# A change to a kernel

A Trainium2 kernel in raw Bass. Each change is traced through the code before it is run; then its result is given, and at the end why.

## The inputs

The reference program's inputs, by name, type and shape:

~~~text
x: float32 [32, 32, 256]
cond_2048: float32 [32, 256]
L0_cond_W_ih: float32 [256, 768]
L0_cond_W_hh: float32 [256, 768]
L0_cond_b_ih: float32 [768]
L0_cond_b_hh: float32 [768]
L0_ffn_w_router: float32 [256, 128]
L0_ffn_w_gate: float32 [256, 1024]
L0_ffn_w_up: float32 [256, 1024]
L0_ffn_w_down: float32 [128, 256]
L0_ffn_amplitudes: float32 [128, 8, 2]
L0_ffn_expert_scale: float32 [128]
L0_ffn_shared_w_gate: float32 [256, 256]
L0_ffn_shared_w_up: float32 [256, 256]
L0_ffn_shared_w_down: float32 [256, 256]
~~~

## The kernel

This version passes the check below. Parts that the changes do not touch are left out, as marked.

~~~python
from contextlib import ExitStack
import concourse.bass as bass
from concourse import mybir
F32 = mybir.dt.float32
F32R = mybir.dt.float32r
BF16 = mybir.dt.bfloat16
ALU = mybir.AluOpType
ACT = mybir.ActivationFunctionType
B, T, D = 32, 32, 256
P = 128
Q = 32
NJ = P // Q
FJ = D // NJ
KB = D // P
TC = P // B
NC = T // TC
E, K, I = 128, 8, 128
TOPK, EPS = 4, 1e-8
UW = 256
NU = K * I // UW + 1
ROUTER = 2 * UW * NU
WCOLS = ROUTER + E
RING = 2
NB = 3
LOWEST, HIGHEST = -3.0e38, 3.0e38
FIRST = 2
HN, R, Z, IN = 0, FJ, 2 * FJ, 3 * FJ
HALF = 3 * FJ
GI = 2 * HALF + FJ
WARM = 40
def build(nc, x, cond, w_ih, w_hh, b_ih, b_hh, w_router, w_gate, w_up, w_down, amplitudes, expert_scale,
          sw_gate, sw_up, sw_down, out):
    with ExitStack() as ctx:
        def sb(name, shape, dt=F32):
            return ctx.enter_context(nc.sbuf_tensor(name, shape, dt))
        def bank(name):
            return ctx.enter_context(nc.psum_tensor(name, [P, 512], F32))
        def sem(name):
            return ctx.enter_context(nc.semaphore(name))
        whh = sb("whh", [P, KB, 3 * D])
        wih = sb("wih", [P, KB, 3 * D])
        wraw = sb("wraw", [P, KB, WCOLS])
        whi = sb("whi", [P, KB, ROUTER], F32R)
        wlo = sb("wlo", [P, KB, ROUTER], F32R)
        wrouter = sb("wrouter", [P, KB, 2, E], F32R)
        draw = sb("draw", [P, 3, D])
        dhi_w = sb("dhi_w", [P, 3, D], F32R)
        dlo_w = sb("dlo_w", [P, 3, D], F32R)
# ... lines 49 to 68 left out
        xj = sb("xj", [P, T, FJ])
        xT = sb("xT", [P, T, FJ])
        xtok = sb("xtok", [P, NC, D])
        h0 = sb("h0", [P, FJ])
# ... lines 73 to 77 left out
        hT0 = sb("hT0", [P, FJ])
# ... lines 79 to 81 left out
        hhalf = sb("hhalf", [P, FJ])
# ... lines 83 to 113 left out
        unit_bank = [bank(f"unit{n}") for n in range(NB)]
# ... lines 115 to 118 left out
        LOGITS, EMT, COEF = slice(0, 2 * E), slice(2 * E, 3 * E), slice(3 * E, 3 * E + K)
        last_turned, last_down = gates[1], gates[0]
        ld_bias = sem("ld_bias")
        ld_wih = sem("ld_wih")
        ld_whh = sem("ld_whh")
        ld_h0 = sem("ld_h0")
        ld_x0 = sem("ld_x0")
        ld_x1 = sem("ld_x1")
        ld_x2 = sem("ld_x2")
        ld_xtok = sem("ld_xtok")
        ld_mix = sem("ld_mix")
        ld_unit = [sem(f"ld_unit{u}") for u in range(NU)]
        ld_router = sem("ld_router")
        ld_down = sem("ld_down")
        const_ready = sem("const_ready")
# ... lines 134 to 150 left out
        x_turned = sem("x_turned")
        w_hi = sem("w_hi")
        w_lo = sem("w_lo")
        gates_ready = sem("gates_ready")
        rz_ready = sem("rz_ready")
        m_ready = sem("m_ready")
        pre_ready = sem("pre_ready")
# ... lines 158 to 160 left out
        hT_ready = sem("hT_ready")
        hhalf_ready = sem("hhalf_ready")
# ... lines 163 to 181 left out
        stored = [sem("stored0"), sem("stored1")]
        TOPK_STEPS = 7
        SPLITS = NU + 2
        LAST = NC - 1
        block = ctx.enter_context(nc.Block())
        def rows(w, s):
            return w.rearrange("(j s c) n -> s j c n", j=NJ, s=KB)[s]
        def gi_slot(n, a):
            early = {(FIRST, 0): (0, 1), (FIRST, 1): (0, 2), (FIRST + 1, 0): (0, 3), (FIRST + 1, 1): (1, 0)}
            return early.get((n, a), (n - 2, a))
        def gi_index(n, a):
            return 2 * (n - FIRST) + a
        def gi_due(c, k):
            return [(n, a) for n in range(FIRST, NC) for a in range(2) if gi_slot(n, a) == (c, k)]
        def x_due(c, k):
            early = {FIRST: (0, 0), FIRST + 1: (0, 2)}
            return [n for n in range(FIRST, NC) if early.get(n, (n - 3, 3)) == (c, k)]
        def after(c, k):
            return (c, k - 1) if k else (c - 1, TC - 1)
        def unit_order(p):
            return list(range(NU)) if p < NC - 1 else [NU - 1] + list(range(NU - 1))
        @block.sync
        def _(sp):
            def load_x(t0, t1, loaded):
                for j in range(NJ):
                    sp.dma_start(xj[Q * j:Q * (j + 1), t0:t1, :], x[:, t0:t1, FJ * j:FJ * (j + 1)])\
                        .then_inc(loaded, 16)
            load_x(0, 2 * TC, ld_x0)
            for s in range(KB):
                sp.dma_start(wih[:, s, :], rows(w_ih, s)).then_inc(ld_wih, 16)
            for s in range(KB):
                sp.dma_start(whh[:, s, 0:D], rows(w_hh, s)[:, :, 2 * D:3 * D]).then_inc(ld_whh, 16)
                sp.dma_start(whh[:, s, D:3 * D], rows(w_hh, s)[:, :, 0:2 * D]).then_inc(ld_whh, 16)
            load_x(2 * TC, 4 * TC, ld_x1)
            for s in range(KB):
                sp.dma_start(wraw[:, s, ROUTER:WCOLS], rows(w_router, s)).then_inc(ld_router, 16)
            for u in range(NU):
                g, up, at = (w_gate, w_up, UW * u) if u < NU - 1 else (sw_gate, sw_up, 0)
                c0 = 2 * UW * u
                for s in range(KB):
                    sp.dma_start(wraw[:, s, c0:c0 + UW], rows(g, s)[:, :, at:at + UW]).then_inc(ld_unit[u], 16)
                    sp.dma_start(wraw[:, s, c0 + UW:c0 + 2 * UW], rows(up, s)[:, :, at:at + UW])\
                        .then_inc(ld_unit[u], 16)
            load_x(4 * TC, T, ld_x2)
            sp.dma_start(draw[:, 0, :], w_down).then_inc(ld_down, 16)
            sp.dma_start(draw[:, 1:3, :], sw_down.rearrange("(s p) n -> p s n", p=P)).then_inc(ld_down, 16)
            for t in range(TC):
                sp.dma_start(xtok[Q * t:Q * (t + 1), :, :],
                             x.rearrange("b (c t) d -> t b c d", t=TC)[t]).then_inc(ld_xtok, 16)
            def relayout(n):
                sp.wait_ge(gi_lo, gi_index(n, 1) + 1)
                if n == FIRST:
                    sp.wait_ge(bias_tok_ready, 6)
                if n >= FIRST + RING:
                    sp.wait_ge(pre_ready, TC * (n - RING + 1))
                for j in range(NJ):
                    sp.dma_start(gi[Q * j:Q * (j + 1), n % RING].bitcast(F32), gi_halves[:, n % 2, j].bitcast(F32))\
                        .then_inc(gi_loaded[n % RING], 16)
            def store(p):
                sp.wait_ge(out_ready, p + 1)
                sp.dma_start(out.rearrange("b (c t) d -> c t b d", t=TC)[p], ot[:, p % 2, :]).then_inc(stored[p % 2], 16)
            relayout(FIRST)
            relayout(FIRST + 1)
            for p in range(NC):
                if FIRST + 2 + p < NC:
                    relayout(FIRST + 2 + p)
                store(p)
            for parity in range(2):
                sp.wait_ge(stored[parity], 16 * (NC // 2))
        @block.gpsimd
        def _(pool):
# ... lines 253 to 272 left out
            def halves(t):
                c, k = t // TC, t % TC
                pool.wait_ge(hT_ready, t + 2)
                if k == 0 and c >= 2:
                    pool.wait_ge(unit_ready, NU * (c - 1))
                pool.tensor_copy(hThi[:, c % 2, :, k, :], hT[:, c % 2, :, k, :]).then_inc(hThi_ready, 1)
                pool.wait_ge(hThi_ready, t + 1)
                pool.tensor_tensor(hTlo[:, c % 2, :, k, :], hT[:, c % 2, :, k, :],
                                   hThi[:, c % 2, :, k, :].bitcast(F32), ALU.subtract).then_inc(hTlo_ready, 1)
            def mix_basis(p):
                pool.wait_ge(coef_ready, p + 1)
                pool.wait_ge(q_ready, NU * p + NU - 1)
                pool.tensor_tensor(qc[:, :].rearrange("p (k i) -> p k i", k=K),
                                   q[:, p % 2, :].rearrange("p (k i) -> p k i", k=K),
                                   coef[:, p % 2, :].rearrange("p (k o) -> p k o", o=1).to_broadcast([P, K, I]),
                                   ALU.mult).then_inc(pool_mix, 1)
                pool.wait_ge(pool_mix, 4 * p + 1)
                pool.tensor_tensor(half[:, :], qc[:, 0:4 * I], qc[:, 4 * I:8 * I], ALU.add).then_inc(pool_mix, 1)
                pool.wait_ge(pool_mix, 4 * p + 2)
                pool.tensor_tensor(quarter[:, :], half[:, 0:2 * I], half[:, 2 * I:4 * I], ALU.add)\
                    .then_inc(pool_mix, 1)
                pool.wait_ge(pool_mix, 4 * p + 3)
                if p >= 1:
                    pool.wait_ge(turned_ready, p)
                pool.tensor_tensor(mixed[:, :], quarter[:, 0:I], quarter[:, I:2 * I], ALU.add)\
                    .then_inc(pool_mix, 1)
            def lo_x(n):
                pool.wait_ge(xhi_ready, n - FIRST + 1)
                pool.tensor_tensor(x_lo[:, n % 2].rearrange("p s b t -> p t s b"),
                                   xT[:, TC * n:TC * (n + 1), :].rearrange("p t (s b) -> p t s b", s=KB),
                                   x_hi[:, n % 2].bitcast(F32).rearrange("p s b t -> p t s b"),
                                   ALU.subtract).then_inc(xlo_ready, 1)
            def lo_gi(n, a):
                pool.wait_ge(gi_hi, gi_index(n, a) + 1)
                part = gi_halves[:, n % 2, 2 * a:2 * a + 2]
                pool.tensor_tensor(part[:, :, HALF + R:HALF + IN], part[:, :, HALF + R:HALF + IN].bitcast(F32),
                                   part[:, :, R:IN].bitcast(F32), ALU.subtract).then_inc(gi_lo, 1)
            def lo_bias():
                for n in range(2):
                    pool.wait_ge(bias_tok_ready, 4)
                    pool.tensor_tensor(gi_halves[:, n, :, HALF:HALF + FJ], bias_tok[:, :, HN:HN + FJ],
                                       gi_halves[:, n, :, HN:HN + FJ].bitcast(F32), ALU.subtract)\
                        .then_inc(bias_tok_ready, 1)
# ... lines 316 to 318 left out
            for c in range(NC):
                for k in range(TC):
# ... lines 321 to 324 left out
                        lo_gi(n, a)
                    for n in x_due(c, k):
                        lo_x(n)
                    if k == 0 and c >= 2:
                        mix_basis(c - 2)
            mix_basis(LAST - 1)
            scaled = q[:, LAST % 2, :]
# ... lines 332 to 338 left out
        def _(act):
            for name, dst in ((b_ih, bi4), (b_hh, bh4)):
                act.dma_start(dst[:, :, :], name.rearrange("(g j c) -> j g c", g=3, j=NJ)).then_inc(ld_bias, 16)
            act.dma_start(h0[:, :], cond.rearrange("b (j c) -> j b c", j=NJ)).then_inc(ld_h0, 16)
            act.wait_ge(const_ready, 16)
            act.activation(ident_r[:, :], ident[:, :], ACT.Copy).then_inc(ident_ready, 1)
            act.wait_ge(ld_wih, 16 * KB)
            act.activation(wih_hi[:, :, :], wih[:, :, :], ACT.Copy).then_inc(wih_split, 1)
            def hi_x(n):
                act.wait_ge(x_turned, max(2, n - 1))
                if n >= FIRST + 2:
                    act.wait_ge(gi_psum, gi_index(n - 2, 1) + 1)
                act.activation(x_hi[:, n % 2].rearrange("p s b t -> p t s b"),
                               xT[:, TC * n:TC * (n + 1), :].rearrange("p t (s b) -> p t s b", s=KB),
                               ACT.Copy).then_inc(xhi_ready, 1)
            act.dma_start(amp[:, :, :], amplitudes).then_inc(ld_mix, 16)
            act.dma_start(scale_e[:, :], expert_scale.rearrange("(e o) -> e o", o=1)).then_inc(ld_mix, 16)
            def hi_gi(n, a):
                act.wait_ge(gi_biased, gi_index(n, a) + 1)
                part = gi_halves[:, n % 2, 2 * a:2 * a + 2]
                act.activation(part[:, :, R:IN], part[:, :, HALF + R:HALF + IN].bitcast(F32), ACT.Copy)\
                    .then_inc(gi_hi, 1)
            def copy_bias_tok():
                act.wait_ge(bias_tok_psum, 1)
                for a in range(2):
                    act.activation(bias_tok[:, 2 * a:2 * a + 2, :], gi_bank[a][:, :].rearrange("p (j n) -> p j n", j=2),
                                   ACT.Copy).then_inc(bias_tok_ready, 1)
                act.wait_ge(bias_tok_ready, 2)
                for n in range(2):
                    act.activation(gi_halves[:, n, :, HN:HN + FJ], bias_tok[:, :, HN:HN + FJ], ACT.Copy)\
                        .then_inc(bias_tok_ready, 1)
            def tanh_rz(t):
                act.wait_ge(gates_ready, t + 1)
                act.activation(trz[:, :], gates[t % 2][:, R:R + 2 * FJ], ACT.Tanh, scale=0.5).then_inc(rz_ready, 1)
                act.wait_ge(rz_ready, t + 1)
                act.activation(sc_mul[:, :, 1], trz[:, FJ:2 * FJ], ACT.Copy, bias=0.5, scale=-0.5)\
                    .then_inc(omz_ready, 1)
            def tanh_n(t):
                act.wait_ge(pre_ready, t + 1)
                act.activation(sc_add[:, :, 0], pre[:, :], ACT.Tanh).then_inc(n_ready, 1)
            def hi_router():
                act.wait_ge(ld_router, 16 * KB)
                act.activation(wrouter[:, :, 0, :], wraw[:, :, ROUTER:WCOLS], ACT.Copy).then_inc(w_hi, 1)
            def hi_unit(u):
                act.wait_ge(ld_unit[u], 16 * 2 * KB)
                cols = slice(2 * UW * u, 2 * UW * (u + 1))
                act.activation(whi[:, :, cols], wraw[:, :, cols], ACT.Copy).then_inc(w_hi, 1)
            def hi_down():
                act.wait_ge(ld_down, 32)
                act.activation(dhi_w[:, :, :], draw[:, :, :], ACT.Copy).then_inc(w_hi, 1)
            def tanh_gate(n):
                act.wait_ge(unit_ready, n + 1)
                if n >= 2:
                    act.wait_ge(p1_ready, n - 1)
                act.activation(th[:, n % 2, :], unit_bank[n % NB][:, 0:UW], ACT.Tanh, scale=0.5)\
                    .then_inc(th_ready, 1)
            def softmax_exp(p):
                act.wait_ge(topk_step, TOPK_STEPS * p + 3)
                act.activation(ex[:, :], lx[:, 0:E], ACT.Exp, bias=negmax[:, :], accum_out=exsum[:, :])\
                    .then_inc(ex_ready, 1)
            def copy_emT(p):
                act.wait_ge(emT_turned, p + 1)
                act.activation(emT[:, :], route[:, EMT], ACT.Copy).then_inc(emT_ready, 1)
            def hi_turned(p, source, parts, step):
                act.wait_ge(turned_ready, step)
                if p >= 2:
                    act.wait_ge(down_ready, p - 1)
                act.activation(dhi[:, p % 2, parts, :], source[:, 0:3 * P].rearrange("p (a b) -> p a b", a=3)[:, parts],
                               ACT.Copy).then_inc(dhi_ready, 1)
            def slot(c, k):
# ... lines 409 to 418 left out
                elif k == 0:
                    if p >= 1:
                        tanh_gate(NU * p - 1)
                    softmax_exp(p)
                elif k == 1:
                    tanh_gate(NU * p)
                elif k == 2:
# ... lines 426 to 429 left out
                elif k == 3:
                    tanh_gate(NU * p + 2)
                    tanh_gate(NU * p + 3)
                if c == 1:
                    if k < TC - 1:
                        hi_unit(2 + k)
                    else:
                        hi_down()
                for n, a in gi_due(*after(c, k)):
                    hi_gi(n, a)
                for n in x_due(c, k):
# ... lines 441 to 459 left out
        def _(pe):
            def x_part(t):
                g = gates[t % 2]
                for j in range(NJ):
                    which, bias = (pick4[:, j, :], bsum[:, 0, :]) if t == 0 else \
                        (pick[0:2 * Q + NJ, j, :], bias3[0:2 * Q + NJ, :])
                    pe.matmul(g[Q * j:Q * (j + 1), 0:4 * FJ], which, bias,
                              start=True, stop=False, skip_group_check=True)
                for s in range(KB):
                    for j in range(NJ):
                        pe.matmul(g[Q * j:Q * (j + 1), R:4 * FJ], xT[:, t, B * s:B * (s + 1)],
                                  wih[:, s, :].rearrange("p (g j c) -> p j g c", g=3, j=NJ)[:, j],
                                  start=False, stop=False, skip_group_check=True)
            def gi_part(n, a):
# ... lines 474 to 480 left out
                if a == 0:
                    pe.wait_ge(xlo_ready, n - FIRST + 1)
                c = gi_slot(n, a)[0]
                if c >= 3:
# ... lines 485 to 492 left out
            def bias_for_tokens():
                pe.wait_ge(bias_step, 11)
                for j in range(NJ):
                    last = pe.matmul(gi_bank[j // 2][:, 4 * FJ * (j % 2):4 * FJ * (j % 2 + 1)],
                                     pick_tok[0:2 * Q + NJ, j, :], bias3[0:2 * Q + NJ, :], start=True, stop=True)
                last.then_inc(bias_tok_psum, 1)
            def inject(t):
                n = t // TC
                if t % TC == 0:
                    pe.wait_ge(gi_loaded[n % RING], 16 * NJ * ((n - FIRST) // RING + 1))
                for a in range(2):
                    pe.matmul(gates[t % 2][:, 0:HALF], ident_r[:, :], gi[:, n % RING, t % TC, HALF * a:HALF * (a + 1)],
                              start=(a == 0), stop=False, skip_group_check=True)
            def h_part(t):
                pe.wait_ge(hT_ready, t + 1)
                g = gates[t % 2]
                for s in range(KB):
                    for j in range(NJ):
                        st = hT0[:, B * s:B * (s + 1)] if t == 0 else hT[:, (t - 1) // TC % 2, s, (t - 1) % TC, :]
                        last = pe.matmul(g[Q * j:Q * (j + 1), HN:HN + 3 * FJ], st,
                                         whh[:, s, :].rearrange("p (g j c) -> p j g c", g=3, j=NJ)[:, j],
                                         start=False, stop=(s == KB - 1), skip_group_check=True)
                last.then_inc(gates_ready, 1)
            def three(dst, p, cols, blocks):
                for s in blocks:
                    for n, (st, w) in enumerate(((hThi, whi), (hThi, wlo), (hTlo, whi))):
                        last = pe.matmul(dst, st[:, p % 2, s, :, :].rearrange("p t b -> p (t b)"), w[:, s, cols],
                                         start=(s == 0 and n == 0), stop=(s == KB - 1 and n == 2))
                return last
            def logits(p):
                pe.wait_ge(hTlo_ready, TC * (p + 1))
                if p == 0:
                    pe.wait_ge(w_lo, 1)
                else:
                    pe.wait_ge(coef_ready, p)
                for s in range(KB):
                    pe.matmul(route[:, LOGITS], hThi[:, p % 2, s, :, :].rearrange("p t b -> p (t b)"),
                              wrouter[:, s, :, :].rearrange("p a e -> p (a e)"),
                              start=(s == 0), stop=False, skip_group_check=True)
                for s in range(KB):
                    last = pe.matmul(route[:, 0:E], hTlo[:, p % 2, s, :, :].rearrange("p t b -> p (t b)"),
                                     wrouter[:, s, 0, :], start=False, stop=(s == KB - 1), skip_group_check=True)
                last.then_inc(logits_ready, 1)
            def unit(n, blocks):
                p = n // NU
                u = unit_order(p)[n % NU]
                if p == 0:
                    pe.wait_ge(w_lo, u + 2)
                if n >= NB and 0 in blocks:
                    pe.wait_ge(q_ready, n - NB + 1)
                last = three(unit_bank[n % NB][:, :], p, slice(2 * UW * u, 2 * UW * (u + 1)), blocks)
                if KB - 1 in blocks:
                    last.then_inc(unit_ready, 1)
            def turn_em(p):
                pe.wait_ge(topk_step, TOPK_STEPS * p + 5)
                pe.transpose(route[:, EMT], em[:, :], ident[:, :]).then_inc(emT_turned, 1)
            def coefficients(p):
                if p == 0:
                    pe.wait_ge(mix_step, 6)
                pe.wait_ge(emT_ready, p + 1)
                pe.matmul(route[:, COEF], emT[:, :], mix[:, :], start=True, stop=True).then_inc(coef_psum, 1)
            def turn_hidden(p):
                pe.wait_ge(q_ready, NU * (p + 1))
                pe.wait_ge(pool_mix, 4 * (p + 1))
                n = p + 4
                if n < NC:
                    pe.wait_ge(gi_biased, gi_index(n, 0) + 1)
                if p >= 1:
                    pe.wait_ge(dlo_ready, p)
                pe.transpose(turned[:, 0:P], mixed[:, :], ident[:, :])
                pe.transpose(turned[:, P:2 * P], shared[:, p % 2, 0:P], ident[:, :])
                pe.transpose(turned[:, 2 * P:3 * P], shared[:, p % 2, P:2 * P], ident[:, :]).then_inc(turned_ready, 1)
            def project(p):
                n = p + 4
                if n < NC:
                    pe.wait_ge(gi_biased, gi_index(n, 1) + 1)
                if p == 0:
                    pe.wait_ge(w_lo, SPLITS)
                pe.wait_ge(dlo_ready, p + (1 if p < LAST - 1 else 2))
                if p >= 1:
                    pe.wait_ge(out_ready, p)
                for a in range(3):
                    for n, (st, w) in enumerate(((dhi, dhi_w), (dhi, dlo_w), (dlo, dhi_w))):
                        last = pe.matmul(down[:, 0:D], st[:, p % 2, a, :], w[:, a, :],
                                         start=(a == 0 and n == 0), stop=(a == 2 and n == 2))
                last.then_inc(down_ready, 1)
            def last_shared_turned():
                pe.wait_ge(q_ready, NU * LAST + 1)
                for a in range(1, 3):
                    last = pe.transpose(last_turned[:, P * a:P * (a + 1)], shared[:, LAST % 2, P * (a - 1):P * a],
                                        ident[:, :])
                last.then_inc(turned_ready, 1)
            def last_shared_projected():
                pe.wait_ge(dlo_ready, LAST)
                for a in range(1, 3):
                    for n, (st, w) in enumerate(((dhi, dhi_w), (dhi, dlo_w), (dlo, dhi_w))):
                        pe.matmul(last_down[:, 0:D], st[:, LAST % 2, a, :], w[:, a, :],
                                  start=(a == 1 and n == 0), stop=False, skip_group_check=True)
# ... lines 591 to 632 left out
            pe.wait_ge(const_ready, 2)
            pe.wait_ge(bias_step, 3)
            pe.wait_ge(x_turned, 1)
            pe.wait_ge(ld_wih, 16 * KB)
            x_part(0)
            pe.wait_ge(ident_ready, 1)
            pe.wait_ge(bias_step, 11)
            pe.wait_ge(ld_whh, 16 * 2 * KB)
            for c in range(NC):
                for k in range(TC):
                    t = TC * c + k
# ... lines 644 to 666 left out
        def _(dve):
# ... lines 668 to 672 left out
            dve.tensor_copy(bsum[:, 0, IN:IN + FJ], bi4[:, 2, :]).then_inc(bias_step, 1)
            dve.wait_ge(bias_step, 3)
            dve.wait_ge(const_ready, 9)
            for a in range(3):
                dve.tensor_copy(bpart[:, a, :], bsum[:, a, :]).then_inc(bias_step, 1)
                dve.wait_ge(bias_step, 4 + 3 * a)
                dve.tensor_copy(bias3[Q * a:Q * a + NJ, :], bpart[:, a, :]).then_inc(bias_step, 1)
                if a < 2:
                    dve.tensor_tensor(bsum[:, a + 1, :], bsum[:, a, :], bpart[:, a, :], ALU.subtract)\
                        .then_inc(bias_step, 1)
                    dve.wait_ge(bias_step, 6 + 3 * a)
            dve.wait_ge(ld_x0, 16 * NJ)
            dve.transpose(xT[:, 0:2 * TC, :].rearrange("p t f -> p (t f)"),
                          xj[:, 0:2 * TC, :].rearrange("p t f -> p (t f)")).then_inc(x_turned, 1)
            dve.wait_ge(ld_h0, 16)
            dve.transpose(hT0[:, :], h0[:, :]).then_inc(hT_ready, 1)
            dve.tensor_scalar(hhalf[:, :], h0[:, :], 0.5, None, ALU.mult).then_inc(hhalf_ready, 1)
            dve.wait_ge(wih_split, 1)
            dve.tensor_tensor(wih_lo[:, 0, :], wih[:, 0, :], wih_hi[:, 0, :].bitcast(F32), ALU.subtract)\
                .then_inc(wih_split, 1)
            def gru_step(t):
# ... lines 694 to 696 left out
                dve.scalar_tensor_tensor(out=m[:, :], in0=trz[:, 0:FJ], scalar=1.0, in1=g[:, HN:HN + FJ],
                                         op0=ALU.add, op1=ALU.mult).then_inc(m_ready, 1)
                dve.wait_ge(m_ready, t + 1)
                share = g[:, IN:IN + FJ] if c < FIRST else gi[:, c % RING, k, 2 * HALF:GI].bitcast(F32)
# ... lines 701 to 707 left out
                dve.tensor_tensor_scan(sc_out[:, :, :].rearrange("p f a -> p (f a)"),
                                       sc_mul[:, :, :].rearrange("p f a -> p (f a)"),
                                       sc_add[:, :, :].rearrange("p f a -> p (f a)"),
                                       0.0, ALU.mult, ALU.add).then_inc(h_ready, 1)
                dve.wait_ge(h_ready, t + 1)
                if k == 0 and c >= 2:
                    dve.wait_ge(hTlo_ready, TC * (c - 1))
                dve.transpose(hT[:, c % 2, :, k, :], sc_out[:, :, 1]).then_inc(hT_ready, 1)
                dve.tensor_scalar(hhalf[:, :], sc_out[:, :, 1], 0.5, None, ALU.mult).then_inc(hhalf_ready, 1)
            def turn_x(t0, t1, loaded):
                dve.wait_ge(loaded, 16 * NJ)
                dve.transpose(xT[:, t0:t1, :].rearrange("p t f -> p (t f)"),
                              xj[:, t0:t1, :].rearrange("p t f -> p (t f)")).then_inc(x_turned, 1)
            def lo_router():
                dve.wait_ge(w_hi, 1)
                dve.tensor_tensor(wrouter[:, :, 1, :], wraw[:, :, ROUTER:WCOLS],
                                  wrouter[:, :, 0, :].bitcast(F32), ALU.subtract).then_inc(w_lo, 1)
            def lo_unit(u):
                dve.wait_ge(w_hi, u + 2)
                cols = slice(2 * UW * u, 2 * UW * (u + 1))
                dve.tensor_tensor(wlo[:, :, cols], wraw[:, :, cols], whi[:, :, cols].bitcast(F32), ALU.subtract)\
                    .then_inc(w_lo, 1)
            def lo_down():
                dve.wait_ge(w_hi, SPLITS)
                dve.tensor_tensor(dlo_w[:, :, :], draw[:, :, :], dhi_w[:, :, :].bitcast(F32), ALU.subtract)\
                    .then_inc(w_lo, 1)
            def mixing_table():
                dve.wait_ge(ld_mix, 32)
                dve.tensor_tensor(amp2[:, :, :], amp[:, :, :], amp[:, :, :], ALU.mult).then_inc(mix_step, 1)
                dve.wait_ge(mix_step, 1)
                dve.tensor_tensor(pk[:, :], amp2[:, :, 0], amp2[:, :, 1], ALU.add).then_inc(mix_step, 1)
                dve.wait_ge(mix_step, 2)
                dve.tensor_reduce(psum_k[:, :], pk[:, :], mybir.AxisListType.X, ALU.add).then_inc(mix_step, 1)
                dve.wait_ge(mix_step, 3)
                dve.tensor_scalar(prec[:, :], psum_k[:, :], EPS, None, ALU.add).then_inc(mix_step, 1)
                dve.wait_ge(mix_step, 4)
                dve.reciprocal(prec[:, :], prec[:, :]).then_inc(mix_step, 1)
                dve.wait_ge(mix_step, 5)
                dve.tensor_scalar(mix[:, :], pk[:, :], prec[:, :], scale_e[:, :], ALU.mult, ALU.mult)\
                    .then_inc(mix_step, 1)
            def gated_p1(n):
                dve.wait_ge(th_ready, n + 1)
                if n >= 2:
                    dve.wait_ge(q_ready, n - 1)
                dve.scalar_tensor_tensor(out=p1[:, n % 2, :], in0=th[:, n % 2, :], scalar=1.0,
                                         in1=unit_bank[n % NB][:, 0:UW], op0=ALU.add, op1=ALU.mult)\
                    .then_inc(p1_ready, 1)
            def gated_q(n):
                p = n // NU
                u = unit_order(p)[n % NU]
                dve.wait_ge(p1_ready, n + 1)
                if n % NU == 0 and p >= 2:
                    dve.wait_ge(pool_mix, 4 * (p - 2) + 1)
                dst = q[:, p % 2, UW * u:UW * (u + 1)] if u < NU - 1 else shared[:, p % 2, :]
                dve.scalar_tensor_tensor(out=dst, in0=p1[:, n % 2, :], scalar=0.5, in1=unit_bank[n % NB][:, UW:2 * UW],
                                         op0=ALU.mult, op1=ALU.mult).then_inc(q_ready, 1)
# ... lines 764 to 776 left out
            def bias_gi(n, a):
                i = gi_index(n, a)
                dve.wait_ge(gi_psum, i + 1)
                if n >= FIRST + 2 and a == 0:
                    dve.wait_ge(gi_loaded[n % RING], 16 * NJ * ((n - FIRST) // RING))
                dve.tensor_tensor(gi_halves[:, n % 2, 2 * a:2 * a + 2, HALF + R:GI].bitcast(F32),
                                  gi_bank[a][:, :].rearrange("p (j n) -> p j n", j=2)[:, :, R:4 * FJ],
                                  bias_tok[:, 2 * a:2 * a + 2, R:4 * FJ], ALU.add).then_inc(gi_biased, 1)
            def copy_logits(p):
                dve.wait_ge(logits_ready, p + 1)
                dve.tensor_reduce(lx[:, 0:E], route[:, LOGITS].rearrange("p (a e) -> p e a", a=2), mybir.AxisListType.X,
                                  ALU.add).then_inc(lx_ready, 1)
            def topk_max(p):
                dve.wait_ge(lx_ready, p + 1)
                dve.max(v8[:, :], lx[:, 0:E]).then_inc(topk_step, 1)
            def topk_keys(p):
                dve.wait_ge(topk_step, TOPK_STEPS * p + 1)
                dve.tensor_scalar(negmax[:, :], v8[:, 0:1], -1.0, None, ALU.mult).then_inc(topk_step, 1)
                dve.tensor_copy(keys[:, 0:TOPK], v8[:, 0:TOPK]).then_inc(topk_step, 1)
            def topk_mark(p):
                dve.wait_ge(topk_step, TOPK_STEPS * p + 3)
                dve.match_replace(out=marked[:, :], in_to_replace=keys[:, :], in_values=lx[:, :],
                                  imm_value=HIGHEST).then_inc(topk_step, 1)
            def topk_em(p):
                dve.wait_ge(topk_step, TOPK_STEPS * p + 4)
                dve.wait_ge(ex_ready, p + 1)
                dve.scalar_tensor_tensor(out=em[:, :], in0=marked[:, 0:E], scalar=HIGHEST, in1=ex[:, :],
                                         op0=ALU.is_equal, op1=ALU.mult, accum_out=sum4[:, :]).then_inc(topk_step, 1)
            def topk_den(p):
                dve.wait_ge(topk_step, TOPK_STEPS * p + 5)
                dve.scalar_tensor_tensor(out=den[:, :], in0=exsum[:, :], scalar=EPS, in1=sum4[:, :],
                                         op0=ALU.mult, op1=ALU.add).then_inc(topk_step, 1)
            def topk_rec(p):
                dve.wait_ge(topk_step, TOPK_STEPS * p + 6)
                dve.reciprocal(rec[:, :], den[:, :]).then_inc(topk_step, 1)
            def scale_coefficients(p):
                dve.wait_ge(topk_step, TOPK_STEPS * (p + 1))
                dve.wait_ge(coef_psum, p + 1)
                dve.tensor_scalar(coef[:, p % 2, :], route[:, COEF], rec[:, :], 0.5 if p == LAST else 1.0,
                                  ALU.mult, ALU.mult).then_inc(coef_ready, 1)
            def lo_turned(p, source, parts, step):
                dve.wait_ge(dhi_ready, step)
                dve.tensor_tensor(dlo[:, p % 2, parts, :], source[:, 0:3 * P].rearrange("p (a b) -> p a b", a=3)[:, parts],
                                  dhi[:, p % 2, parts, :].bitcast(F32), ALU.subtract).then_inc(dlo_ready, 1)
            def residual(p, source):
                dve.wait_ge(down_ready, p + 1)
                if p == 0:
                    dve.wait_ge(ld_xtok, 16 * TC)
                if p >= 2:
                    dve.wait_ge(stored[p % 2], 16 * (p // 2))
                dve.tensor_tensor(ot[:, p % 2, :], source[:, 0:D], xtok[:, p, :], ALU.add).then_inc(out_ready, 1)
            def slot(c, k):
                p = c - 1
                for n, a in gi_due(*after(c, k)):
                    bias_gi(n, a)
                if c == 0:
                    if k == 0:
                        turn_x(2 * TC, 4 * TC, ld_x1)
                    if k == 1:
                        lo_router()
                        mixing_table()
                    if k == 2:
                        lo_unit(0)
# ... lines 840 to 866 left out
                    gated_q(NU * p + 3)
                    if p >= 1:
                        residual(p - 1, down)
                if c == 1:
                    if k < TC - 1:
                        lo_unit(2 + k)
                    else:
                        lo_down()
                for n in x_due(c, k):
                    if n >= FIRST + 2:
                        turn_x(TC * n, TC * (n + 1), ld_x2)
# ... lines 878 to 904 left out
_INS = ['x', 'cond_2048', 'L0_cond_W_ih', 'L0_cond_W_hh', 'L0_cond_b_ih', 'L0_cond_b_hh', 'L0_ffn_w_router',
        'L0_ffn_w_gate', 'L0_ffn_w_up', 'L0_ffn_w_down', 'L0_ffn_amplitudes', 'L0_ffn_expert_scale',
        'L0_ffn_shared_w_gate', 'L0_ffn_shared_w_up', 'L0_ffn_shared_w_down']
_OUT = ((B, T, D), 'float32')
def kernel(**inputs):
# ... lines 910 to 915 left out
    for name in _INS:
        a = _np.ascontiguousarray(inputs[name])
        arrays[f"in_{name}_dram"] = a
        args.append(nc.dram_tensor(f"in_{name}_dram", a.shape, _mybir.dt.from_np(a.dtype), kind="ExternalInput").ap())
    shape, dtype = _OUT
    out = nc.dram_tensor("out_0_dram", shape, _mybir.dt.from_np(_np.dtype(dtype)), kind="ExternalOutput").ap()
# ... lines 922 to 925 left out
~~~

## The check

Each version is built for the chip and then run in the instruction-level simulator with its race detector on. The run must end, and the outputs must be finite and agree with the reference within bounds. A version can fail by a data race, a semaphore race, a deadlock, NaN or inf, wrong values, a read of memory that it has not written, or a refusal by the build. The simulator fills memory that was never written with NaN and refuses most reads of bytes that still belong to an earlier tile.

## Change 1, to the kernel above

~~~diff
--- before.py
+++ after.py
@@ -18,8 +18,6 @@
 TOPK, EPS = 4, 1e-8
 UW = 256
 NU = K * I // UW + 1
-ROUTER = 2 * UW * NU
-WCOLS = ROUTER + E
 RING = 2
 NB = 3
 LOWEST, HIGHEST = -3.0e38, 3.0e38
@@ -39,9 +37,10 @@
             return ctx.enter_context(nc.semaphore(name))
         whh = sb("whh", [P, KB, 3 * D])
         wih = sb("wih", [P, KB, 3 * D])
-        wraw = sb("wraw", [P, KB, WCOLS])
-        whi = sb("whi", [P, KB, ROUTER], F32R)
-        wlo = sb("wlo", [P, KB, ROUTER], F32R)
+        wraw = sb("wraw", [P, KB, 2, UW * NU])
+        whi = sb("whi", [P, KB, 2, UW * NU], F32R)
+        wlo = sb("wlo", [P, KB, 2, UW * NU], F32R)
+        rraw = sb("rraw", [P, KB, E])
         wrouter = sb("wrouter", [P, KB, 2, E], F32R)
         draw = sb("draw", [P, 3, D])
         dhi_w = sb("dhi_w", [P, 3, D], F32R)
@@ -119,15 +118,16 @@
         LOGITS, EMT, COEF = slice(0, 2 * E), slice(2 * E, 3 * E), slice(3 * E, 3 * E + K)
         last_turned, last_down = gates[1], gates[0]
         ld_bias = sem("ld_bias")
-        ld_wih = sem("ld_wih")
-        ld_whh = sem("ld_whh")
+        ld_wih = [sem(f"ld_wih{s}") for s in range(KB)]
+        ld_whh = [sem(f"ld_whh{s}") for s in range(KB)]
         ld_h0 = sem("ld_h0")
         ld_x0 = sem("ld_x0")
         ld_x1 = sem("ld_x1")
         ld_x2 = sem("ld_x2")
         ld_xtok = sem("ld_xtok")
         ld_mix = sem("ld_mix")
-        ld_unit = [sem(f"ld_unit{u}") for u in range(NU)]
+        ld_routed = sem("ld_routed")
+        ld_shared = sem("ld_shared")
         ld_router = sem("ld_router")
         ld_down = sem("ld_down")
         const_ready = sem("const_ready")
@@ -151,6 +151,7 @@
         x_turned = sem("x_turned")
         w_hi = sem("w_hi")
         w_lo = sem("w_lo")
+        w_lo_late = sem("w_lo_late")
         gates_ready = sem("gates_ready")
         rz_ready = sem("rz_ready")
         m_ready = sem("m_ready")
@@ -182,12 +183,13 @@
         stored = [sem("stored0"), sem("stored1")]
         TOPK_STEPS = 7
         SPLITS = NU + 2
+        EARLY_UNITS = 2
         LAST = NC - 1
         block = ctx.enter_context(nc.Block())
         def rows(w, s):
             return w.rearrange("(j s c) n -> s j c n", j=NJ, s=KB)[s]
         def gi_slot(n, a):
-            early = {(FIRST, 0): (0, 1), (FIRST, 1): (0, 2), (FIRST + 1, 0): (0, 3), (FIRST + 1, 1): (1, 0)}
+            early = {(FIRST, 0): (0, 1), (FIRST, 1): (0, 2), (FIRST + 1, 0): (0, 3), (FIRST + 1, 1): (1, 3)}
             return early.get((n, a), (n - 2, a))
         def gi_index(n, a):
             return 2 * (n - FIRST) + a
@@ -200,29 +202,25 @@
             return (c, k - 1) if k else (c - 1, TC - 1)
         def unit_order(p):
             return list(range(NU)) if p < NC - 1 else [NU - 1] + list(range(NU - 1))
+        def load_x(queue, t0, t1, loaded):
+            for j in range(NJ):
+                queue.dma_start(xj[Q * j:Q * (j + 1), t0:t1, :], x[:, t0:t1, FJ * j:FJ * (j + 1)]).then_inc(loaded, 16)
         @block.sync
         def _(sp):
-            def load_x(t0, t1, loaded):
-                for j in range(NJ):
-                    sp.dma_start(xj[Q * j:Q * (j + 1), t0:t1, :], x[:, t0:t1, FJ * j:FJ * (j + 1)])\
-                        .then_inc(loaded, 16)
-            load_x(0, 2 * TC, ld_x0)
             for s in range(KB):
-                sp.dma_start(wih[:, s, :], rows(w_ih, s)).then_inc(ld_wih, 16)
+                sp.dma_start(wih[:, s, :], rows(w_ih, s)).then_inc(ld_wih[s], 16)
             for s in range(KB):
-                sp.dma_start(whh[:, s, 0:D], rows(w_hh, s)[:, :, 2 * D:3 * D]).then_inc(ld_whh, 16)
-                sp.dma_start(whh[:, s, D:3 * D], rows(w_hh, s)[:, :, 0:2 * D]).then_inc(ld_whh, 16)
-            load_x(2 * TC, 4 * TC, ld_x1)
+                sp.dma_start(whh[:, s, 0:D], rows(w_hh, s)[:, :, 2 * D:3 * D]).then_inc(ld_whh[s], 16)
+                sp.dma_start(whh[:, s, D:3 * D], rows(w_hh, s)[:, :, 0:2 * D]).then_inc(ld_whh[s], 16)
+            load_x(sp, TC, 4 * TC, ld_x1)
             for s in range(KB):
-                sp.dma_start(wraw[:, s, ROUTER:WCOLS], rows(w_router, s)).then_inc(ld_router, 16)
-            for u in range(NU):
-                g, up, at = (w_gate, w_up, UW * u) if u < NU - 1 else (sw_gate, sw_up, 0)
-                c0 = 2 * UW * u
+                sp.dma_start(rraw[:, s, :], rows(w_router, s)).then_inc(ld_router, 16)
+            for g, up, loaded, c0, c1 in ((w_gate, w_up, ld_routed, 0, K * I),
+                                          (sw_gate, sw_up, ld_shared, K * I, K * I + 2 * I)):
                 for s in range(KB):
-                    sp.dma_start(wraw[:, s, c0:c0 + UW], rows(g, s)[:, :, at:at + UW]).then_inc(ld_unit[u], 16)
-                    sp.dma_start(wraw[:, s, c0 + UW:c0 + 2 * UW], rows(up, s)[:, :, at:at + UW])\
-                        .then_inc(ld_unit[u], 16)
-            load_x(4 * TC, T, ld_x2)
+                    sp.dma_start(wraw[:, s, 0, c0:c1], rows(g, s)).then_inc(loaded, 16)
+                    sp.dma_start(wraw[:, s, 1, c0:c1], rows(up, s)).then_inc(loaded, 16)
+            load_x(sp, 4 * TC, T, ld_x2)
             sp.dma_start(draw[:, 0, :], w_down).then_inc(ld_down, 16)
             sp.dma_start(draw[:, 1:3, :], sw_down.rearrange("(s p) n -> p s n", p=P)).then_inc(ld_down, 16)
             for t in range(TC):
@@ -296,6 +294,16 @@
                     pool.wait_ge(turned_ready, p)
                 pool.tensor_tensor(mixed[:, :], quarter[:, 0:I], quarter[:, I:2 * I], ALU.add)\
                     .then_inc(pool_mix, 1)
+            def lo_unit(u):
+                pool.wait_ge(w_hi, u + 2)
+                cols = slice(UW * u, UW * (u + 1))
+                for s in range(KB):
+                    pool.tensor_tensor(wlo[:, s, :, cols], wraw[:, s, :, cols], whi[:, s, :, cols].bitcast(F32),
+                                       ALU.subtract).then_inc(w_lo_late, 1)
+            def lo_down():
+                pool.wait_ge(w_hi, SPLITS)
+                pool.tensor_tensor(dlo_w[:, :, :], draw[:, :, :], dhi_w[:, :, :].bitcast(F32), ALU.subtract)\
+                    .then_inc(w_lo_late, 1)
             def lo_x(n):
                 pool.wait_ge(xhi_ready, n - FIRST + 1)
                 pool.tensor_tensor(x_lo[:, n % 2].rearrange("p s b t -> p t s b"),
@@ -325,6 +333,14 @@
                         lo_gi(n, a)
                     for n in x_due(c, k):
                         lo_x(n)
+                    if c == 1:
+                        if k == 0:
+                            lo_unit(2)
+                            lo_unit(3)
+                        if k == 1:
+                            lo_unit(4)
+                        if k == 3:
+                            lo_down()
                     if k == 0 and c >= 2:
                         mix_basis(c - 2)
             mix_basis(LAST - 1)
@@ -339,13 +355,15 @@
         def _(act):
             for name, dst in ((b_ih, bi4), (b_hh, bh4)):
                 act.dma_start(dst[:, :, :], name.rearrange("(g j c) -> j g c", g=3, j=NJ)).then_inc(ld_bias, 16)
+            load_x(act, 0, TC, ld_x0)
             act.dma_start(h0[:, :], cond.rearrange("b (j c) -> j b c", j=NJ)).then_inc(ld_h0, 16)
             act.wait_ge(const_ready, 16)
             act.activation(ident_r[:, :], ident[:, :], ACT.Copy).then_inc(ident_ready, 1)
-            act.wait_ge(ld_wih, 16 * KB)
+            for s in range(KB):
+                act.wait_ge(ld_wih[s], 16)
             act.activation(wih_hi[:, :, :], wih[:, :, :], ACT.Copy).then_inc(wih_split, 1)
             def hi_x(n):
-                act.wait_ge(x_turned, max(2, n - 1))
+                act.wait_ge(x_turned, n)
                 if n >= FIRST + 2:
                     act.wait_ge(gi_psum, gi_index(n - 2, 1) + 1)
                 act.activation(x_hi[:, n % 2].rearrange("p s b t -> p t s b"),
@@ -378,11 +396,11 @@
                 act.activation(sc_add[:, :, 0], pre[:, :], ACT.Tanh).then_inc(n_ready, 1)
             def hi_router():
                 act.wait_ge(ld_router, 16 * KB)
-                act.activation(wrouter[:, :, 0, :], wraw[:, :, ROUTER:WCOLS], ACT.Copy).then_inc(w_hi, 1)
+                act.activation(wrouter[:, :, 0, :], rraw[:, :, :], ACT.Copy).then_inc(w_hi, 1)
             def hi_unit(u):
-                act.wait_ge(ld_unit[u], 16 * 2 * KB)
-                cols = slice(2 * UW * u, 2 * UW * (u + 1))
-                act.activation(whi[:, :, cols], wraw[:, :, cols], ACT.Copy).then_inc(w_hi, 1)
+                act.wait_ge(ld_routed if u < NU - 1 else ld_shared, 16 * 2 * KB)
+                cols = slice(UW * u, UW * (u + 1))
+                act.activation(whi[:, :, :, cols], wraw[:, :, :, cols], ACT.Copy).then_inc(w_hi, 1)
             def hi_down():
                 act.wait_ge(ld_down, 32)
                 act.activation(dhi_w[:, :, :], draw[:, :, :], ACT.Copy).then_inc(w_hi, 1)
@@ -419,6 +437,9 @@
                 elif k == 0:
                     if p >= 1:
                         tanh_gate(NU * p - 1)
+                    else:
+                        hi_unit(2)
+                        hi_unit(3)
                     softmax_exp(p)
                 elif k == 1:
                     tanh_gate(NU * p)
@@ -430,11 +451,10 @@
                 elif k == 3:
                     tanh_gate(NU * p + 2)
                     tanh_gate(NU * p + 3)
-                if c == 1:
-                    if k < TC - 1:
-                        hi_unit(2 + k)
-                    else:
-                        hi_down()
+                if (c, k) == (1, 1):
+                    hi_unit(4)
+                if (c, k) == (1, 2):
+                    hi_down()
                 for n, a in gi_due(*after(c, k)):
                     hi_gi(n, a)
                 for n in x_due(c, k):
@@ -460,12 +480,16 @@
         def _(pe):
             def x_part(t):
                 g = gates[t % 2]
+                if t == TC:
+                    pe.wait_ge(x_turned, 2)
                 for j in range(NJ):
                     which, bias = (pick4[:, j, :], bsum[:, 0, :]) if t == 0 else \
                         (pick[0:2 * Q + NJ, j, :], bias3[0:2 * Q + NJ, :])
                     pe.matmul(g[Q * j:Q * (j + 1), 0:4 * FJ], which, bias,
                               start=True, stop=False, skip_group_check=True)
                 for s in range(KB):
+                    if t == 0:
+                        pe.wait_ge(ld_wih[s], 16)
                     for j in range(NJ):
                         pe.matmul(g[Q * j:Q * (j + 1), R:4 * FJ], xT[:, t, B * s:B * (s + 1)],
                                   wih[:, s, :].rearrange("p (g j c) -> p j g c", g=3, j=NJ)[:, j],
@@ -507,6 +531,8 @@
                 pe.wait_ge(hT_ready, t + 1)
                 g = gates[t % 2]
                 for s in range(KB):
+                    if t == 0:
+                        pe.wait_ge(ld_whh[s], 32)
                     for j in range(NJ):
                         st = hT0[:, B * s:B * (s + 1)] if t == 0 else hT[:, (t - 1) // TC % 2, s, (t - 1) % TC, :]
                         last = pe.matmul(g[Q * j:Q * (j + 1), HN:HN + 3 * FJ], st,
@@ -516,7 +542,7 @@
             def three(dst, p, cols, blocks):
                 for s in blocks:
                     for n, (st, w) in enumerate(((hThi, whi), (hThi, wlo), (hTlo, whi))):
-                        last = pe.matmul(dst, st[:, p % 2, s, :, :].rearrange("p t b -> p (t b)"), w[:, s, cols],
+                        last = pe.matmul(dst, st[:, p % 2, s, :, :].rearrange("p t b -> p (t b)"), w[:, s, :, cols],
                                          start=(s == 0 and n == 0), stop=(s == KB - 1 and n == 2))
                 return last
             def logits(p):
@@ -537,10 +563,13 @@
                 p = n // NU
                 u = unit_order(p)[n % NU]
                 if p == 0:
-                    pe.wait_ge(w_lo, u + 2)
+                    if u < EARLY_UNITS:
+                        pe.wait_ge(w_lo, u + 2)
+                    else:
+                        pe.wait_ge(w_lo_late, KB * (u - EARLY_UNITS) + blocks[-1] + 1)
                 if n >= NB and 0 in blocks:
                     pe.wait_ge(q_ready, n - NB + 1)
-                last = three(unit_bank[n % NB][:, :], p, slice(2 * UW * u, 2 * UW * (u + 1)), blocks)
+                last = three(unit_bank[n % NB][:, :].rearrange("p (g n) -> p g n", g=2), p, slice(UW * u, UW * (u + 1)), blocks)
                 if KB - 1 in blocks:
                     last.then_inc(unit_ready, 1)
             def turn_em(p):
@@ -567,7 +596,7 @@
                 if n < NC:
                     pe.wait_ge(gi_biased, gi_index(n, 1) + 1)
                 if p == 0:
-                    pe.wait_ge(w_lo, SPLITS)
+                    pe.wait_ge(w_lo_late, KB * (NU - EARLY_UNITS) + 1)
                 pe.wait_ge(dlo_ready, p + (1 if p < LAST - 1 else 2))
                 if p >= 1:
                     pe.wait_ge(out_ready, p)
@@ -633,11 +662,9 @@
             pe.wait_ge(const_ready, 2)
             pe.wait_ge(bias_step, 3)
             pe.wait_ge(x_turned, 1)
-            pe.wait_ge(ld_wih, 16 * KB)
             x_part(0)
             pe.wait_ge(ident_ready, 1)
             pe.wait_ge(bias_step, 11)
-            pe.wait_ge(ld_whh, 16 * 2 * KB)
             for c in range(NC):
                 for k in range(TC):
                     t = TC * c + k
@@ -673,6 +700,12 @@
             dve.tensor_copy(bsum[:, 0, IN:IN + FJ], bi4[:, 2, :]).then_inc(bias_step, 1)
             dve.wait_ge(bias_step, 3)
             dve.wait_ge(const_ready, 9)
+            dve.wait_ge(ld_x0, 16 * NJ)
+            dve.transpose(xT[:, 0:TC, :].rearrange("p t f -> p (t f)"),
+                          xj[:, 0:TC, :].rearrange("p t f -> p (t f)")).then_inc(x_turned, 1)
+            dve.wait_ge(ld_h0, 16)
+            dve.transpose(hT0[:, :], h0[:, :]).then_inc(hT_ready, 1)
+            dve.tensor_scalar(hhalf[:, :], h0[:, :], 0.5, None, ALU.mult).then_inc(hhalf_ready, 1)
             for a in range(3):
                 dve.tensor_copy(bpart[:, a, :], bsum[:, a, :]).then_inc(bias_step, 1)
                 dve.wait_ge(bias_step, 4 + 3 * a)
@@ -681,12 +714,6 @@
                     dve.tensor_tensor(bsum[:, a + 1, :], bsum[:, a, :], bpart[:, a, :], ALU.subtract)\
                         .then_inc(bias_step, 1)
                     dve.wait_ge(bias_step, 6 + 3 * a)
-            dve.wait_ge(ld_x0, 16 * NJ)
-            dve.transpose(xT[:, 0:2 * TC, :].rearrange("p t f -> p (t f)"),
-                          xj[:, 0:2 * TC, :].rearrange("p t f -> p (t f)")).then_inc(x_turned, 1)
-            dve.wait_ge(ld_h0, 16)
-            dve.transpose(hT0[:, :], h0[:, :]).then_inc(hT_ready, 1)
-            dve.tensor_scalar(hhalf[:, :], h0[:, :], 0.5, None, ALU.mult).then_inc(hhalf_ready, 1)
             dve.wait_ge(wih_split, 1)
             dve.tensor_tensor(wih_lo[:, 0, :], wih[:, 0, :], wih_hi[:, 0, :].bitcast(F32), ALU.subtract)\
                 .then_inc(wih_split, 1)
@@ -720,17 +747,13 @@
                               xj[:, t0:t1, :].rearrange("p t f -> p (t f)")).then_inc(x_turned, 1)
             def lo_router():
                 dve.wait_ge(w_hi, 1)
-                dve.tensor_tensor(wrouter[:, :, 1, :], wraw[:, :, ROUTER:WCOLS],
+                dve.tensor_tensor(wrouter[:, :, 1, :], rraw[:, :, :],
                                   wrouter[:, :, 0, :].bitcast(F32), ALU.subtract).then_inc(w_lo, 1)
             def lo_unit(u):
                 dve.wait_ge(w_hi, u + 2)
-                cols = slice(2 * UW * u, 2 * UW * (u + 1))
-                dve.tensor_tensor(wlo[:, :, cols], wraw[:, :, cols], whi[:, :, cols].bitcast(F32), ALU.subtract)\
-                    .then_inc(w_lo, 1)
-            def lo_down():
-                dve.wait_ge(w_hi, SPLITS)
-                dve.tensor_tensor(dlo_w[:, :, :], draw[:, :, :], dhi_w[:, :, :].bitcast(F32), ALU.subtract)\
-                    .then_inc(w_lo, 1)
+                cols = slice(UW * u, UW * (u + 1))
+                dve.tensor_tensor(wlo[:, :, :, cols], wraw[:, :, :, cols], whi[:, :, :, cols].bitcast(F32),
+                                  ALU.subtract).then_inc(w_lo, 1)
             def mixing_table():
                 dve.wait_ge(ld_mix, 32)
                 dve.tensor_tensor(amp2[:, :, :], amp[:, :, :], amp[:, :, :], ALU.mult).then_inc(mix_step, 1)
@@ -831,8 +854,9 @@
                     bias_gi(n, a)
                 if c == 0:
                     if k == 0:
-                        turn_x(2 * TC, 4 * TC, ld_x1)
+                        turn_x(TC, 3 * TC, ld_x1)
                     if k == 1:
+                        turn_x(3 * TC, 4 * TC, ld_x1)
                         lo_router()
                         mixing_table()
                     if k == 2:
@@ -867,11 +891,6 @@
                     gated_q(NU * p + 3)
                     if p >= 1:
                         residual(p - 1, down)
-                if c == 1:
-                    if k < TC - 1:
-                        lo_unit(2 + k)
-                    else:
-                        lo_down()
                 for n in x_due(c, k):
                     if n >= FIRST + 2:
                         turn_x(TC * n, TC * (n + 1), ld_x2)
~~~

### Trace

1. The diff in order.
- `ROUTER`/`WCOLS` go. `wraw`, `whi`, `wlo` become `[P, KB, 2, UW * NU]`, and `rraw` is new.
- `ld_wih` and `ld_whh` become one semaphore per `s`. `ld_unit` becomes `ld_routed`/`ld_shared`. `w_lo_late` and `EARLY_UNITS` are new.
- `gi_slot(FIRST+1, 1)` moves from (1,0) to (1,3).
- `load_x` takes a queue. SP loads x from `TC` on, and ACT loads steps 0 to 3.
- GpSimd gains `lo_unit` and `lo_down`, which fill `wlo`/`dlo_w` for units 2 to 4 and the down weights.
- ACT: `hi_x` waits `n`; `hi_unit`/`hi_down` change places, and `hi_unit` its layout.
- PE: new waits in `x_part`, `h_part`, `unit`, `project`; `three` uses a 3-D moving operand and output.
- DVE: the x and h0 transposes move before the bias loop, `turn_x` is split, and late `lo_*` calls go.

2. Shapes. NU = 8·128/256+1 = 5, so the new width is 1280 and each `s` holds 2·1280 = 2560 columns, the old `ROUTER`. The router's 128 columns moved into `rraw`. Space is unchanged: 2·2688 became 2·2560 + 2·128 elements.

3. Does every `wraw` column get its bytes under the new name? The routed loop writes columns 0:1024 from full-width `w_gate`/`w_up`. The shared loop writes 1024:1280 from 256-wide `sw_gate`/`sw_up`. Unit u reads `slice(UW * u, UW * (u + 1))`; u=0 is 0:256, u=3 is 768:1024, u=4 is 1024:1280. Plane 0 is gate and plane 1 is up. The new output view `"p (g n) -> p g n"` puts gate in bank columns 0:256 and up in 256:512, which is what `tanh_gate` and `gated_q` read. Router bytes go to `rraw`, read by `hi_router` after 32 and by `lo_router` after `w_hi` 1.

4. Load counts. `ld_routed` receives 2·KB = 4 transfers, 64, and the wait is `16 * 2 * KB` = 64; `ld_shared` likewise. `ld_wih[s]` gets 16 and is waited at 16. `ld_whh[s]` gets two transfers, 32, waited at 32. The full-count rule for DMA in the Trainium skill's page "DMA: Bandwidth & Descriptors" is thus met: no wait is for a partial total. `x_part(0)` and `h_part(0)` cover both `s` before any later PE read of those weights.

5. x transposes. ACT's `load_x(act, 0, TC, ld_x0)` gives 4·16 = 64, the DVE wait. `x_turned` becomes 1 for steps 0:4, 2 for 4:12, 3 for 12:16, then 4 at n=4 and so on.
- `hi_x(2)` needs 8:12 and waits 2; `hi_x(3)` needs 12:16 and waits 3; `hi_x(4)` waits 4; `hi_x(7)` waits 7.
- `hi_x(3)` is due at (0,2), after DVE's (0,1).
- On PE, steps 0 to 3 rest on `x_turned` 1, and step 4 waits 2, which covers 4 to 7. From step 8 the token path is used: `lo_x` follows `xhi_ready`, so its read of `xT` is ordered as well.

6. Does the DVE hoist break the bias loop? It now runs between `wait_ge(const_ready, 9)` and the first `bpart` copy. `bias_step` 3 was already awaited, and the loop still counts 4,5,6 / 7,8,9 / 10,11. The hoisted instructions write `xT`, `hT0`, `hhalf` only, and keep their load waits. `hT_ready` reaches 1 as before. The loads they need sit on the ACT queue ahead of ACT's first wait, so nothing can circle back.

7. The split weights. `w_hi` counts router 1, units 0 to 4 as 2 to 6, down 7 = `SPLITS`, provided ACT's slots of c=0 (left out) do the router and units 0, 1 as the DVE's waits imply. In c=1 ACT issues units 2 and 3 at k=0, unit 4 at k=1, down at k=2: 4, 5, 6, 7. Pool waits `u + 2` = 4, 5, 6, then 7.
- `w_lo_late` goes 1,2 for unit 2, 3,4 for unit 3, 5,6 for unit 4, 7 for down.
- PE's wait `KB * (u - EARLY_UNITS) + blocks[-1] + 1` gives 1 for unit 2 block 0 alone, 2 when block 1 is last, 6 for unit 4's end. `project(0)` waits 7.
- `w_lo` now reaches 3 and is waited at 1, 2, 3.
Each semaphore has one incrementing engine.

8. Could Pool, now waiting on ACT inside its step loop, close a cycle? Pool (1,0) needs `hi_unit(2)` and `hi_unit(3)`, which precede `softmax_exp(0)` and need only `ld_routed`; SP issues those loads before any SP wait. Pool (1,1) needs `hi_unit(4)`, behind `tanh_gate(0)`, which needs PE unit 0, and that rests on DVE's `w_lo` 2 and halves of chunk 0. Pool (1,3) needs `hi_down`. ACT meets none of these behind a Pool result of a later slot in the printed lines. PE's unit placement is in a part left out; units 2 to 4 rest on Pool slots (1,0) and (1,1), and the gates for 2 and 3 are only read at ACT k=3. No cycle emerges.

9. The moved `gi` piece. (3,1) now sits at (1,3), still after (3,0) at (0,3) and before (4,0) at (2,0), so `gi_index` order holds. `bias_gi(3,1)` and `hi_gi(3,1)` move together to (2,0) through `after`.
- `relayout(3)` waits `gi_lo` 4, and its consumer is `inject(12)`, so a slot in c=2 suffices.
- Are `x_hi[1]`/`x_lo[1]` still intact? Their next writer, `hi_x(5)` at (2,3), waits `gi_psum` 4, the end of `gi_part(3,1)`; `lo_x(5)` follows it.
- `turn_hidden(0)` still waits `gi_biased` 5, after (3,1)'s 4.
The body of `gi_part` and Pool's `lo_gi` slot are partly left out, so their own waits are not judged.

10. Operand rules. `hi_unit` and DVE `lo_unit` use three free dims; Pool's `lo_x` already shows that rank, and the Trainium skill's page on DVE scalar operands names three 3-D patterns for this layout. Pool touches only SBUF here, as "PSUM — Partial Sum Buffer" requires. Each matmul writes 2·256 = 512 fp32, one bank, and `start` falls once over all of it. Pool's two instructions per unit have independent operands, so its cores need no wait between them. DVE and Pool write disjoint `wlo` columns.

11. Weighing. No fault emerges in the counts, layouts or moved reads. The riskiest new access is PE's read of `wlo` for unit 2 split by block, closed by the `w_lo_late` wait with `blocks[-1] + 1` against one increment per `s`. Next is the later `gi_part(3,1)`, held by `hi_x(5)`'s `gi_psum` wait. What remains uncertain is the order inside left-out slots. The forecast is that the version passes.

Verdict before the run: it passes the check (chance of passing: 85 in 100).

### Result

The version passed the check.

## Why change 1 passed

A near version failed with a semaphore race:

~~~text
SemaphoreRace: PE (I-928) waits for semaphore $101 ld_wih >= 16, which can be met by SP (I-52) (incremented it to 16) and also by SP (I-53) (incremented it to 32): on hardware the wait may pass after either.
~~~

From that version to this one:

~~~diff
--- before.py
+++ after.py
@@ -119,6 +119,6 @@
         last_turned, last_down = gates[1], gates[0]
         ld_bias = sem("ld_bias")
-        ld_wih = sem("ld_wih")
-        ld_whh = sem("ld_whh")
+        ld_wih = [sem(f"ld_wih{s}") for s in range(KB)]
+        ld_whh = [sem(f"ld_whh{s}") for s in range(KB)]
         ld_h0 = sem("ld_h0")
         ld_x0 = sem("ld_x0")
@@ -209,8 +209,8 @@
         def _(sp):
             for s in range(KB):
-                sp.dma_start(wih[:, s, :], rows(w_ih, s)).then_inc(ld_wih, 16)
+                sp.dma_start(wih[:, s, :], rows(w_ih, s)).then_inc(ld_wih[s], 16)
             for s in range(KB):
-                sp.dma_start(whh[:, s, 0:D], rows(w_hh, s)[:, :, 2 * D:3 * D]).then_inc(ld_whh, 16)
-                sp.dma_start(whh[:, s, D:3 * D], rows(w_hh, s)[:, :, 0:2 * D]).then_inc(ld_whh, 16)
+                sp.dma_start(whh[:, s, 0:D], rows(w_hh, s)[:, :, 2 * D:3 * D]).then_inc(ld_whh[s], 16)
+                sp.dma_start(whh[:, s, D:3 * D], rows(w_hh, s)[:, :, 0:2 * D]).then_inc(ld_whh[s], 16)
             load_x(sp, TC, 4 * TC, ld_x1)
             for s in range(KB):
@@ -360,5 +360,6 @@
             act.wait_ge(const_ready, 16)
             act.activation(ident_r[:, :], ident[:, :], ACT.Copy).then_inc(ident_ready, 1)
-            act.wait_ge(ld_wih, 16 * KB)
+            for s in range(KB):
+                act.wait_ge(ld_wih[s], 16)
             act.activation(wih_hi[:, :, :], wih[:, :, :], ACT.Copy).then_inc(wih_split, 1)
             def hi_x(n):
@@ -489,5 +490,5 @@
                 for s in range(KB):
                     if t == 0:
-                        pe.wait_ge(ld_wih, 16 * (s + 1))
+                        pe.wait_ge(ld_wih[s], 16)
                     for j in range(NJ):
                         pe.matmul(g[Q * j:Q * (j + 1), R:4 * FJ], xT[:, t, B * s:B * (s + 1)],
@@ -532,5 +533,5 @@
                 for s in range(KB):
                     if t == 0:
-                        pe.wait_ge(ld_whh, 16 * 2 * (s + 1))
+                        pe.wait_ge(ld_whh[s], 32)
                     for j in range(NJ):
                         st = hT0[:, B * s:B * (s + 1)] if t == 0 else hT[:, (t - 1) // TC % 2, s, (t - 1) % TC, :]
~~~

The near version broke at the first step's weight waits. PE now starts on block 0 of `wih` before block 1 need have landed, so it needs a wait that only that block's transfer can meet. `pe.wait_ge(ld_wih[s], 16)` is such a wait: one DMA increments each `ld_wih[s]`, once, by 16.

The near version kept one `ld_wih` for both blocks and waited `16 * (s + 1)`. Its message names the first wait, `>= 16`, which SP (I-52), reaching 16, or SP (I-53), reaching 32, can meet. The Trainium skill's page "DMA: Bandwidth & Descriptors" states the rule behind this: two DMAs in flight on one semaphore can fill the count together, so 16 does not say that the first block has landed.

The same change in `ld_whh` matters too: with the shared name, `16 * 2 * (s + 1)` = 32 at `s` = 0 was a partial total of four transfers, 64. The message does not name that wait; likely it would race as well (not run by itself). Now `ld_whh[s]` receives exactly 32. ACT's old wait, `16 * KB` = 32, was already a full total; its loop over both semaphores keeps it so. In the passing kernel before the change, PE also waited for full totals, `16 * KB` and `16 * 2 * KB`.

The trace in hindsight. Step 4 decided it: it counted 16 on each `ld_wih[s]` and 32 on each `ld_whh[s]`, and saw that no wait is for a partial total. The last step ranked the split `wlo` read as riskiest instead; its count, 1 for unit 2 block 0 and 7 for the down weights, also holds.

Step 7's ACT order for c=0, step 8's unit placement on PE and step 9's `gi_part` rested on left-out lines. The pass settles these three doubts for the check: no deadlock and no race arose there. It settles nothing about the chip.

To carry over. Where a change lets an engine start after part of a group of DMA loads, check that each wait is the full total of its own semaphore, or that every increment it does not count is ordered after the wait or after the increments it counts; otherwise a partial total on a semaphore shared by transfers in flight can be met by the wrong one.
